# A change to a kernel

A Trainium2 kernel in Tile. Each change is traced through the code before it is run; then its result is given, and at the end why.

## The inputs

The reference program's inputs, by name, type and shape:

~~~text
x: float32 [8, 256, 256]
ctx_1024: float32 [8, 77, 256]
mask_BxSxS2_bk1: bool [8, 256, 77]
L0_attn_w_attn: float32 [256, 768]
L0_attn_b_attn: float32 [768]
L0_attn_w_proj: float32 [256, 256]
L0_attn_b_proj: float32 [256]
L0_xattn_Wq: float32 [256, 1024]
L0_xattn_Wk: float32 [256, 1024]
L0_xattn_Wv: float32 [256, 1024]
L0_xattn_Wo: float32 [1024, 256]
L0_ffn_Wg: float32 [256, 8]
L0_ffn_W1: float32 [8, 256, 1024]
L0_ffn_b1: float32 [8, 1024]
L0_ffn_W2: float32 [8, 1024, 256]
L0_ffn_b2: float32 [8, 256]
L1_attn_W_attn: float32 [768, 256]
L1_attn_b_attn: float32 [768]
L1_attn_W_proj: float32 [256, 256]
L1_attn_b_proj: float32 [256]
L1_xattn_Wq: float32 [16, 256, 64]
L1_xattn_Wk: float32 [16, 256, 64]
L1_xattn_Wv: float32 [16, 256, 64]
L1_xattn_bq: float32 [16, 64]
L1_xattn_bk: float32 [16, 64]
L1_xattn_bv: float32 [16, 64]
L1_xattn_Wo: float32 [1024, 256]
L1_xattn_bo: float32 [256]
L1_ffn_router_w: float32 [8, 256]
L1_ffn_rg: float32 [8, 256, 1024]
L1_ffn_ru: float32 [8, 256, 1024]
L1_ffn_rd: float32 [8, 1024, 256]
L1_ffn_sg: float32 [256, 2048]
L1_ffn_su: float32 [256, 2048]
L1_ffn_sd: float32 [2048, 256]
L2_attn_W_qkv: float32 [768, 256]
L2_attn_proj: float32 [16, 16, 128]
L2_attn_W_out: float32 [256, 256]
L2_attn_b_out: float32 [256]
L2_xattn_q_w: float32 [256, 256]
L2_xattn_q_b: float32 [256]
L2_xattn_kv_w: float32 [512, 256]
L2_xattn_kv_b: float32 [512]
L2_xattn_qn_w: float32 [16]
L2_xattn_qn_b: float32 [16]
L2_xattn_kn_w: float32 [16]
L2_xattn_kn_b: float32 [16]
L2_xattn_out_w: float32 [256, 256]
L2_xattn_out_b: float32 [256]
L2_ffn_router_w: float32 [256, 14]
L2_ffn_rms_w: float32 [14, 256]
L2_ffn_w1: float32 [14, 256, 512]
L2_ffn_w2: float32 [14, 512, 256]
L2_ffn_rms_w_s: float32 [2, 256]
L2_ffn_w1_s: float32 [2, 256, 512]
L2_ffn_w2_s: float32 [2, 512, 256]
L3_attn_rms_w: float32 [256]
L3_attn_in_proj_w: float32 [1288, 256]
L3_attn_conv_w: float32 [768, 4]
L3_attn_conv_b: float32 [768]
L3_attn_dt_bias: float32 [8]
L3_attn_A_log: float32 [8]
L3_attn_Dp: float32 [8]
L3_attn_norm_w: float32 [512]
L3_attn_out_proj_w: float32 [256, 512]
L3_xattn_Wq: float32 [256, 256]
L3_xattn_bq: float32 [256]
L3_xattn_Wk: float32 [256, 256]
L3_xattn_bk: float32 [256]
L3_xattn_Wv: float32 [256, 256]
L3_xattn_bv: float32 [256]
L3_xattn_Wp: float32 [256, 256]
L3_xattn_bp: float32 [256]
L3_ffn_W_exp: float32 [256, 1024]
L3_ffn_b_exp: float32 [1024]
L3_ffn_up_weights: float32 [10, 512, 2, 2]
L3_ffn_up_bias: float32 [1024]
L3_ffn_down_weights: float32 [10, 512, 2, 2]
L3_ffn_W_con: float32 [1024, 256]
L3_ffn_b_con: float32 [256]
L3_ffn_down_bias: float32 [256]
~~~

## The kernel

This version passes the check below. Parts that the changes do not touch are left out, as marked.

~~~python
import math
from contextlib import ExitStack
import concourse.bass as bass
import concourse.tile as tile
from concourse import mybir
from concourse.masks import make_identity
F32 = mybir.dt.float32
BF = mybir.dt.bfloat16
I32 = mybir.dt.int32
I8 = mybir.dt.int8
U32 = mybir.dt.uint32
U8 = mybir.dt.uint8
# ... lines 13 to 17 left out
P = 128
NB = 8
# ... lines 20 to 22 left out
NBLK = 4
H = 16
SC = 77
# ... lines 26 to 40 left out
NFM = _n
# ... lines 42 to 50 left out
class Build:
# ... lines 52 to 56 left out
        self.const = pool("const")
        self.xp = pool("xp", 2)
        self.wp = pool("wp", 5)
# ... lines 60 to 66 left out
        self.XT = [None] * NBLK
# ... lines 68 to 72 left out
        self.slots = {}
# ... lines 74 to 87 left out
        while any(local for _, local in self.todo):
# ... lines 89 to 97 left out
    def t(self, pool, shape, tag, dt=F32, bufs=None):
        self.n += 1
        return pool.tile(list(shape), dt, tag=tag, name=f"{tag}_{self.n}", **({} if bufs is None else {"bufs": bufs}))
# ... lines 101 to 120 left out
    def fm(self, name):
        at, w = FM[name]
        return self.fmt[:, at : at + w]
# ... lines 124 to 129 left out
    def row(self, name):
        r, at, w = ROWS[name]
        return self.rows(r)[:, at : at + w]
# ... lines 133 to 143 left out
        self.ident = self.t(c, [P, P], "ident")
# ... lines 145 to 160 left out
        self.triu = self.t(c, [P, P], "triu")
# ... lines 162 to 180 left out
        ps = self.ps()
# ... lines 182 to 189 left out
    def norm(self, i, r, square=False):
        nc = self.nc
        st = self.t(self.sm, [P, 6], "st")
# ... lines 193 to 225 left out
        rows = src.shape[0]
        ps = self.ps()
# ... lines 228 to 230 left out
    def pow2(self, pool, m, tag, below=1.0 - 2.0**-24, bufs=None):
        nc = self.nc
        sh = [P, m.shape[1]]
# ... lines 234 to 252 left out
    def quant_w(self, pool, w1, loaded, n, more=None, behind=None):
        nc = self.nc
        WT, W = loaded
        m = self.t(pool, [P, n], "wm")
        ins = self.absmax(m, WT)
        if behind is not None:
            self.after(ins.ins, [behind.ins])
        p1, _ = self.pow2(pool, m, "wa")
        p1b, r1b = self.bf(pool, p1, "ws"), self.bf(pool, self.inverse(pool, p1, -1, "wi"), "wr")
        for at in range(0, n, 4):
# ... lines 263 to 269 left out
        p2, _ = self.pow2(pool, m, "wb")
# ... lines 271 to 280 left out
        for at in range(0, n, 4):
# ... lines 282 to 291 left out
        ps = self.ps()
# ... lines 293 to 296 left out
    def quant_x(self, pool, w1, m, tag):
        nc = self.nc
        p1, _ = self.pow2(pool, m, tag + "a")
# ... lines 300 to 303 left out
        ps = self.ps()
        self.to_row(ps, r1b)
        nc.vector.tensor_copy(R, ps[:, :D])
        def four(pool, x, out):
# ... lines 308 to 312 left out
            p2, _ = self.pow2(pool, m2, "xb")
# ... lines 314 to 332 left out
    def l0_attn(self):
        nc, a = self.nc, self.a
        pair = lambda name, n: (
            self.load_w(a[f"L0_attn_w_{name}T"], n, D), self.load_w(a[f"L0_attn_w_{name}"], 2, n * P)
        )
        with ExitStack() as ctx:
            w1 = ctx.enter_context(self.tc.tile_pool(name="l0a1", bufs=1))
            loaded = pair("attn", 6)
            row = self.rows(0)
            self.later_loads()
            with self.tc.tile_pool(name="l0aw", bufs=1) as ww:
# ... lines 344 to 347 left out
                ):
                    pb = self.psb()
                    A = self.t(ww, [P, 4, 4, 4, 8], f"sel{n}", BF)
# ... lines 351 to 357 left out
                    src = pb[:, : 4 * P].rearrange("p (g n) -> p g n", g=4)
# ... lines 359 to 386 left out
            st = {}
            def quants(blk):
                yield from four(w2, lambda i: self.X[4 * blk + i], XQ[blk])
            def qkv(b):
# ... lines 391 to 410 left out
                k1, _ = self.pow2(w2, mk, "k1")
# ... lines 412 to 417 left out
                f1, _ = self.pow2(w2, mf, "f1")
# ... lines 419 to 438 left out
                k2_, _ = self.pow2(w2, m2, "k2")
# ... lines 440 to 462 left out
                f2, _ = self.pow2(w2, m4, "f2", bufs=4)
# ... lines 464 to 672 left out
            for s in range(NB + 2):
                A = sums(s) if s < NB else none
                Q = qkv(s + 1) if s + 1 < NB else none
                X = quants(s // 2 + 1) if s % 2 == 0 and s // 2 + 1 < NBLK else none
                C, E = (columns(s - 1), by_query(s - 1)) if 0 <= s - 1 < NB else (none, none)
# ... lines 678 to 707 left out
    def cross64(self, pre, bias, mask, row, route):
        nc, a = self.nc, self.a
        with ExitStack() as ctx:
# ... lines 711 to 716 left out
            Wo = self.load_w(a[pre + "_Wo"], 8, 256)
# ... lines 718 to 758 left out
            def weights(b, qT):
                Pt = []
                for t in range(2):
# ... lines 762 to 765 left out
                    for hf in range(2):
                        two = [self.ps()[:, : 4 * SC].rearrange("p (h s) -> p h s", h=4) for par in range(2)]
# ... lines 768 to 777 left out
                        for par in range(2):
# ... lines 779 to 781 left out
                            src = psv
                            if mask is not None:
# ... lines 784 to 789 left out
                                src = po
# ... lines 791 to 858 left out
        for at in range(0, n, 8 * P):
# ... lines 860 to 864 left out
        for at in range((U0 * 256, m, U2 * 256)[kind], m, 8 * P):
# ... lines 866 to 869 left out
        self.slots[kind] = (xg, eo, zeroed)
    def after(self, ins, others):
        info = mybir.DependencyInfo(mybir.DependencyClass.Sync, mybir.DependencyReason.DATA)
        for o in others:
            self.tc.add_manual_dep(ins, o.name, info, reason="rows of the same table")
    def scatter(self, xg, slots, i, x):
        key = f"slots{self.n_slot_sets}"
        for k in range(2):
            ins = self.nc.gpsimd.indirect_dma_start(
# ... lines 879 to 882 left out
            ).ins
            if self.scattered:
                self.tc.declare_no_dep(ins, group=key, reason="different rows")
            self.tc.add_to_no_dep_group(key, ins)
            self.after(ins, self.zeroed)
            self.scattered.append(ins)
    def fetch(self, pool, j, table, rows, nf, nb):
# ... lines 890 to 900 left out
        if 2 * n1 > 2048:
            W1, W2 = (get(self.t(self.wp, [P, 2048], "w"), n) for n in ("_W1t", "_W2t"))
        else:
            w = get(self.t(self.wp, [P, 2048], "w"), "_Wt")
# ... lines 905 to 911 left out
    def fetch_x(self, pool, j, route):
        gx = [self.t(pool, [P, D], f"gx{t}", bufs=4) for t in range(2)]
        for t in range(2):
            self.after(self.gather(gx[t], route.xg, route.rows[:, t, j : j + 1]).ins, self.scattered)
        return gx
    def turned(self, pool, gx, more, scale):
        nc = self.nc
        gT = self.t(pool, [P, 2, 256], "gT")
        ps = self.ps()
        for k in range(2):
            for t in range(2):
                nc.tensor.transpose(
                    ps[:, k * 256 + t * P : k * 256 + (t + 1) * P], gx[t][:, k * P : (k + 1) * P], self.ident
# ... lines 925 to 931 left out
    def routed_tiles(self, px, pool, usual, n, route, *how):
        used = []
        def each(j):
            how[-1](j)
            if j == 2:
                used.append(self.nc.values_load(route.used[0:1, 0:1], min_val=NT * P // 128, max_val=n))
# ... lines 938 to 940 left out
    def some_tiles(self, px, pool, start, n, route, table, nf, nb, func, scale, bias, each):
# ... lines 942 to 950 left out
        for j in range(start, n):
# ... lines 952 to 962 left out
                    nc.scalar.activation(hT[:, f : f + 2, :], ps.rearrange("p (m n) -> p m n", m=2), func)
            if j + 1 < n:
                gT = self.turned(px, xs[j + 1], experts[j + 1][2], scale)
            ps = self.ps()
# ... lines 967 to 973 stand in the diff
            each(j)
    def l0_ffn(self, route):
        nc, a = self.nc, self.a
        with ExitStack() as ctx:
# ... lines 978 to 990 left out
            def each(j):
                if j == 1:
                    route.places()
                if j == 3:
                    comb = route.combined(w1)
                    for i in range(0, NT, 4):
                        ps = self.ps()
                        for k in range(4):
                            nc.tensor.transpose(ps[:8, k * P : (k + 1) * P], comb[:, i + k, :], self.ident)
# ... lines 1000 to 1006 left out
    def expert(self, pool, XT, W1, W2, nf, func, src, acc, comb, e, bias, last, W3=None, between=None, blocks=NBLK):
        nc = self.nc
        for blk in range(blocks):
# ... lines 1010 to 1012 left out
            for f in range(nf):
                ps = self.ps()
                self.mm(ps, [(W1[:, k, f * P : (f + 1) * P], XT[blk][:, k, :]) for k in range(2)])
                nc.scalar.activation(hT[:, f, :], ps, func, **({"bias": bias(f)} if bias else {}))
                if W3 is not None:
                    ps = self.ps()
                    self.mm(ps, [(W3[:, k, f * P : (f + 1) * P], XT[blk][:, k, :]) for k in range(2)])
                    nc.vector.tensor_tensor(hT[:, f, :], hT[:, f, :], ps, ALU.mult)
            for t in range(4):
                i = 4 * blk + t
                ps = self.ps()
                self.mm(ps[:, :D], [(hT[:, f, t * P : (t + 1) * P], W2[:, f, :]) for f in range(nf)])
                if comb is None:
                    nc.vector.tensor_tensor(acc[i], ps[:, :D], src[i], ALU.add)
                else:
                    nc.vector.scalar_tensor_tensor(acc[i], ps[:, :D], comb[:, i, e : e + 1], src[i], ALU.mult, ALU.add)
# ... lines 1029 to 1032 left out
    def combine(self, pool, hot, vals, E):
        out = []
        for k in range(2):
            o = self.t(pool, [P, NT, E], f"comb{k}")
            self.nc.vector.tensor_tensor(o, hot[k], vals[:, :, k : k + 1].to_broadcast([P, NT, E]), ALU.mult)
            out.append(o)
        self.nc.vector.tensor_tensor(out[0], out[0], out[1], ALU.add)
        return out[0]
    def l1_attn(self):
        nc, a = self.nc, self.a
        with ExitStack() as ctx:
# ... lines 1044 to 1049 left out
            bk, bq = self.fm("l1_bk"), self.fm("l1_bq")
            mxps, vps = [], []
            for n in range(2):
                mxps.append([self.t(w1, [P, 4, 4, 32], f"mxp{n}{t}") for t in range(2)])
# ... lines 1054 to 1058 left out
                vps.append(v)
            rows = [slice(32 * j, 32 * j + 32) for j in range(4)]
            many = lambda m, n: m.unsqueeze(1).to_broadcast([P, n, m.shape[1]])
# ... lines 1062 to 1122 left out
            def weights(q2, k):
# ... lines 1124 to 1168 left out
    def heads_out(self, b, oT, W, row, pool, eps=None, route=None):
# ... lines 1170 to 1187 left out
    def project(self, b, both, W, row, pool, route=None):
# ... lines 1189 to 1255 left out
    def l1_rest(self, hT):
        nc = self.nc
        Wg, Wu, Wd = self.l1w
        XT = self.XT[NBLK - 1]
# ... lines 1260 to 1275 left out
    def l2_attn(self):
        nc, a = self.nc, self.a
        with ExitStack() as ctx:
# ... lines 1279 to 1282 left out
            Wo = w[:, 1536:].rearrange("p (k n) -> p k n", k=2)
# ... lines 1284 to 1286 left out
            def fill(n):
                for _ in range(n):
                    next(rest, None)
# ... lines 1290 to 1397 left out
        rows, n = v.shape[:2]
# ... lines 1399 to 1404 left out
        rows, n = v.shape
# ... lines 1406 to 1409 left out
        for _ in range(3):
# ... lines 1411 to 1416 left out
        rows = q.shape[0]
# ... lines 1418 to 1422 left out
    def l2_keys(self, pool):
# ... lines 1424 to 1432 left out
        row = self.rows(2)
# ... lines 1434 to 1438 left out
        for n, at in enumerate(list(range(0, NC, P)) + [None]):
# ... lines 1440 to 1458 left out
    def l2_xattn(self, route):
        nc, a = self.nc, self.a
        with ExitStack() as ctx:
# ... lines 1462 to 1496 left out
            def queries(b):
# ... lines 1498 to 1514 left out
                nc.vector.tensor_tensor(
                    q.rearrange("p t h d -> p (t h) d"), ps.rearrange("p (n d) -> p n d", d=16),
                    r.unsqueeze(2).to_broadcast([P, 32, 16]), ALU.mult,
                )
                return q, v
            def rotated(b, q, v):
                qp = qpad[b % 3][:, :, :, :16]
                over = lambda t: t.unsqueeze(2).to_broadcast([P, 2, H] + list(t.shape[2:]))
                u1, u2 = (self.t(w2, [P, 512], n).rearrange("p (t h d) -> p t h d", t=2, h=H) for n in ("sq", "u2"))
                for u in range(2):
                    nc.gpsimd.tensor_tensor(
                        u2[:, :, :, u::2], q[:, :, :, 1 - u :: 2], over(other[:, :, :, u]), ALU.mult
                    )
                flat = lambda t: t.rearrange("p t d u -> p t (d u)")
                nc.vector.tensor_tensor(u1, q, over(flat(own)), ALU.mult)
                nc.vector.tensor_tensor(u1, u1, over(flat(more)), ALU.add)
                nc.gpsimd.tensor_tensor(qp, u1, u2, ALU.add)
                return qpad[b % 3], v
            def shift(b, qp, between=None):
# ... lines 1534 to 1537 left out
                tiles = [slice(t * P, (t + 1) * P) for t in range(2)]
# ... lines 1539 to 1550 left out
                for t, c in enumerate(tiles):
                    pt = self.ps().rearrange("p (g s) -> p g s", g=4)
                    for g in range(4):
                        nc.tensor.transpose(pt[:, g, :], mxps[t][:, g].rearrange("p j d -> p (j d)"), self.ident)
                    nc.vector.tensor_tensor(qT[:, :, c], pt, qT[:, :, c], ALU.add)
                return qT
            def weights(b, q2):
                e = []
                for gp in range(2):
# ... lines 1560 to 1567 left out
                    for j in range(4):
                        nc.scalar.activation(o[:, j], ps[j], AF.Exp, scale=0.25)
                    e.append(o)
# ... lines 1571 to 1587 left out
            ahead.append(rotated(1, *begun))
            for b in range(NB):
                e, v = weights(b, q2), ahead[0][1]
# ... lines 1591 to 1597 left out
                if b + 2 < NB:
                    ahead.append(rotated(b + 2, *begun))
                self.tick()
            self.settle_local()
    def l2_shared(self, pool, blk, r):
        nc = self.nc
        ps = self.ps()
        for t in range(4):
            i = 4 * blk + t
            nc.tensor.matmul(
# ... lines 1608 to 1614 stand in the diff
            W1 = w[:, :1024].rearrange("p (k n) -> p k n", k=2)
            W2 = w[:, 1024:].rearrange("p (f n) -> p f n", f=4)
            hT = self.t(pool, [P, 4, 512], "hTs")
            for f in range(4):
                ps = self.ps()
                self.mm(ps, [(W1[:, k, f * P : (f + 1) * P], xr[:, k, :]) for k in range(2)])
                nc.scalar.activation(hT[:, f, :], ps, AF.Silu)
                yield
            for t in range(4):
                x = self.X[4 * blk + t]
                ps = self.ps()
                self.mm(ps[:, :D], [(hT[:, f, t * P : (t + 1) * P], W2[:, f, :]) for f in range(4)])
                self.mark = nc.vector.tensor_tensor(x, ps[:, :D], x, ALU.add)
                yield
    def l2_ffn(self, route):
        nc, a = self.nc, self.a
        self.l2s = self.t(self.l2s_pool, [P, 2, 2048], "l2s")
        for n in range(2):
# ... lines 1633 to 1637 left out
            for k in range(2):
                c, v = 2 * n + k, self.l2s[:, n, 512 * k : 512 * k + 512]
                nc.gpsimd.tensor_scalar(v, v, self.fm("l2f_rw")[:, c : c + 1], 1.0, ALU.mult, ALU.mult)
        self.l2r = route.r
        with ExitStack() as ctx:
            px = ctx.enter_context(self.tc.tile_pool(name="l2f1", bufs=2))
            front = ExitStack()
            w4 = front.enter_context(self.tc.tile_pool(name="l2fh", bufs=2))
            first = self.l2_shared(w4, 0, route.r)
            for n in range(6):
                next(first)
# ... lines 1649 to 1652 left out
            def each(j):
                if j == -1:
                    for _ in first:
                        pass
                    for _ in self.l2_shared(w4, 1, route.r):
                        pass
                    front.close()
                    made["pool"] = ctx.enter_context(self.tc.tile_pool(name="l2f2", bufs=2))
                    made["prep"] = self.l3_prep(made["pool"])
                    return
# ... lines 1663 to 1672 stand in the diff
            w1 = ctx.enter_context(self.tc.tile_pool(name="l3a1", bufs=1))
            w2 = ctx.enter_context(self.tc.tile_pool(name="l3a2", bufs=2))
            Wi = a["L3_attn_Wi"]
            inner = ExitStack()
            w4 = inner.enter_context(self.tc.tile_pool(name="l3a4", bufs=1))
            def rest():
                keys, n, b = {}, 0, 0
                def key():
                    nonlocal b
                    if b < NB:
                        keys[b] = self.l3_keys(w4, b, Wkv, bkv, mask)
                        next(keys[b])
                        yield
                    if b:
                        for _ in keys.pop(b - 1):
# ... lines 1688 to 1690 left out
                for blk in (2, 3):
                    for _ in self.l2_shared(w4, blk, self.l2r):
                        yield
                        n += 1
                        if n >= 13 and n % 4 == 1:
                            yield from key()
                while b <= NB:
                    yield from key()
            more = rest()
# ... lines 1700 to 1731 stand in the diff
                (kvs[:, 272 * b : 272 * (b + 1)] if b < 7 else spare[:, :272]).rearrange("p (g n) -> p g n", g=2)
                for b in range(NB)
            ]
# ... lines 1735 to 1749 stand in the diff
                r = self.t(self.sm, [P, 4], "r4")
                self.rsqrt(r, self.ms[blk], 1.0, 1e-5)
                yield
                for t in range(4):
                    x = self.t(self.tmp, [P, D], "xb")
                    nc.gpsimd.tensor_scalar(x, self.X[4 * blk + t], r[:, t : t + 1], 1.0, ALU.mult, ALU.mult)
                    self.transpose_to(out[:, :, t * P : (t + 1) * P], x, 2)
                yield
                yield from steps(blk, out)
            def steps(blk, xr):
                bt = lambda t: t.unsqueeze(1).to_broadcast([P, 4, 8])
# ... lines 1761 to 1763 left out
                for i in range(4):
                    self.mm(ps[:, i, :], [(xr[:, k, i * P : (i + 1) * P], Wt[:, k, :]) for k in range(2)])
                nc.vector.tensor_tensor(z, ps, bt(self.row("l3_dtb")), ALU.add)
                nc.scalar.activation(u, z, AF.Abs)
                nc.scalar.activation(u, u, AF.Exp, scale=-1.0)
# ... lines 1769 to 1778 left out
                nc.vector.tensor_tensor(ad, dt, bt(na), ALU.mult)
                yield
                ps = self.ps()[:, :32].rearrange("p (i e) -> p i e", e=8)
                for i in range(4):
                    self.mm(
                        ps[:, i, :],
                        [(self.triu, ad[:, i, :])]
                        + ([(maskg[:, 1, :], ad[:, i - 1, :])] if i % 2 else []),
                    )
                nc.vector.tensor_copy(cs, ps)
                nc.vector.tensor_scalar(csp[:, :, :, :8], ps.unsqueeze(2).to_broadcast([P, 4, 4, 8]), -1.0, None, ALU.mult)
                yield
# ... lines 1791 to 1796 stand in the diff
                nc.gpsimd.memset(xp[:, :, 0:3], 0.0)
                for c in (4, 0, 2):
                    ps = self.ps()
                    for m in range(2):
                        self.mm(
                            ps[:, m * S : (m + 1) * S],
                            [(Wx[:, k, (c + m) * P : (c + m + 1) * P], xr[:, k, cols]) for k in range(2)],
# ... lines 1804 to 1808 left out
                for c in (4, 5, 0, 1, 2, 3):
                    o = cv[:, c, :]
                    nc.vector.tensor_scalar(
                        o, xp[:, c, 0:S], cw[:, 4 * c : 4 * c + 1], cb[:, c : c + 1], ALU.mult, ALU.add
                    )
                    for k in range(1, 4):
                        nc.vector.scalar_tensor_tensor(
                            o, xp[:, c, k : k + S], cw[:, 4 * c + k : 4 * c + k + 1], o, ALU.mult, ALU.add
# ... lines 1817 to 1819 left out
                for c in range(0, 4, 2):
                    ps = self.ps()
                    for m in range(2):
                        self.mm(
                            ps[:, m * S : (m + 1) * S],
                            [(Wz[:, k, (c + m) * P : (c + m + 1) * P], xr[:, k, cols]) for k in range(2)],
                        )
                    pz.append(ps)
# ... lines 1828 to 1831 left out
            def weights(b, cv, dt, cs, csT):
                t0 = 2 * (b % 2)
                ps = [self.ps().rearrange("p (n s) -> p n s", n=2) for j in range(4)]
                for n in range(2):
                    for j, r in enumerate(rows):
                        nc.tensor.matmul(
                            ps[j][:, n, :], sel[r, n, j, :], csT[r, t0 * P : t0 * P + S], start=True, stop=True
                        )
                E = [Es[(2 * b + n) % 3] for n in range(2)]
                for j in range(4):
                    for n in range(2):
                        h = 4 * n + j
                        for t, c in ((0, slice(0, S)), (1, slice(S, 384))):
# ... lines 1845 to 1848 left out
                                nc.vector.tensor_scalar(o, i, at, 0.0, ALU.add, ALU.max)
                self.tick()
                G = self.t(w3, [P, 384], "G")
                ps = self.ps()
# ... lines 1853 to 1859 stand in the diff
                xd = xds[b % 2]
                for t in range(2):
                    ps = self.ps()
                    for c in range(4):
                        nc.tensor.transpose(ps[:, c * P : (c + 1) * P], cv[:, c, t * P : (t + 1) * P], self.ident)
                    nc.vector.tensor_tensor(
                        xd[:, t],
                        ps.rearrange("p (h d) -> p h d", h=8),
                        dt[:, t0 + t, :].unsqueeze(2).to_broadcast([P, 8, 64]),
                        ALU.mult,
# ... lines 1870 to 1875 stand in the diff
                for c in range(4):
                    if c % 2 == 0:
                        ps = self.ps().rearrange("p (m s) -> p m s", m=2)
                    for t in range(2):
# ... lines 1880 to 1885 left out
                    nc.vector.scalar_tensor_tensor(
                        y[:, c, :], cv[:, c, :], dp[:, c : c + 1], ps[:, c % 2, :], ALU.mult, ALU.add
# ... lines 1888 to 1894 left out
                for t in range(2):
                    self.mm(p2[:, t : t + 1], [(sq[:, c, t * P : (t + 1) * P], onec) for c in range(4)])
# ... lines 1897 to 1900 left out
                for t in range(2):
# ... lines 1902 to 1904 left out
                    ps = self.ps()
                    self.mm(ps[:, :D], [(y[:, c, t * P : (t + 1) * P], Wo[:, c, :]) for c in range(4)])
                    r = self.t(self.tmp, [P, D], "res")
                    nc.vector.scalar_tensor_tensor(r, ps[:, :D], r2[:, t : t + 1], x2, ALU.mult, ALU.add)
# ... lines 1909 to 1916 stand in the diff
                pass
            inner.close()
            room.append(slot())
            w3 = ctx.enter_context(self.tc.tile_pool(name="l3a3", bufs=2))
            free = self.l2s.rearrange("p n c -> p (n c)")
            Es = [free[:, 1536 * n : 1536 * (n + 1)].rearrange("p (j c) -> p j c", j=4) for n in range(2)]
            Es.append(self.t(w3, [P, 4, 384], "E", bufs=1))
            xds = [free[:, 3072:].rearrange("p (t h d) -> p t h d", t=2, h=8), self.t(w3, [P, 2, 8, 64], "xd", bufs=1)]
            following = iter(())
            for b in range(NB):
                blk = b // 2
                if b % 2 == 0 and blk + 1 < NBLK:
                    following = block(blk + 1)
                    next(following)
                self.tick()
                E, xd = weights(b, cv, *sts[blk])
                last = (b, cv, zs, E, xd)
                if b + 1 < NB:
                    if b % 2:
                        for _ in following:
                            pass
                    cv, zs = inputs(b + 1, xrs[(b + 1) // 2])
                    next(following, None)
# ... lines 1940 to 1942 left out
    def head_softmax(self, q, n):
        nc = self.nc
        rows = q.shape[0]
        bc = lambda t: t.unsqueeze(2).to_broadcast([rows, n, 16])
# ... lines 1947 to 1949 left out
        nc.scalar.activation(q, q, AF.Exp)
# ... lines 1951 to 1954 left out
    def head_mask(self, blk):
        nc = self.nc
        nc.gpsimd.memset(blk, 1.0)
        for base, cm, st in ((0, 1, -16), (15, -1, 16)):
            nc.gpsimd.affine_select(
                out=blk, in_=blk, compare_op=ALU.is_ge, fill=0.0, base=base, pattern=[[st, 8], [0, 16]], channel_multiplier=cm
            )
        return blk
    def l3_keys(self, pool, b, W, bkv, blk):
# ... lines 1964 to 1966 left out
        ps = self.ps()
# ... lines 1968 to 1972 left out
        ps = self.ps()
        for g in range(2):
# ... lines 1975 to 1978 left out
            nc.vector.tensor_tensor(kvs[:, g, :P], pg[:, :P], blk.rearrange("p h d -> p (h d)"), ALU.mult)
            nc.vector.tensor_scalar(kvs[:, g, P:], blk[:, :, 0], pg[:, P : P + 1], None, ALU.mult)
    def l3_xattn(self):
        nc, a = self.nc, self.a
        with ExitStack() as ctx:
            w2 = ctx.enter_context(self.tc.tile_pool(name="l3x2", bufs=2))
            W = self.load_w(a["L3_xattn_W"], 2, 1024)
            def queries(b):
# ... lines 1987 to 1990 left out
                nc.vector.tensor_tensor(
                    q,
                    ps.rearrange("p (t n) -> p t n", t=2),
                    self.row("l3x_bq").unsqueeze(1).to_broadcast([P, 2, D]),
# ... lines 1995 to 1998 left out
            def rest(b, q):
                yield
                kvs, qTs = self.kvss[b], []
                for t in range(2):
                    qT = self.t(w2, [P, 2, P], f"qT{t}")
                    self.transpose_to(qT, q[:, t, :], 2)
                    qTs.append(qT)
                yield
                both = []
                for t in range(2):
# ... lines 2009 to 2014 left out
                    for g in range(2):
                        nc.vector.tensor_tensor(
                            o[:, g * P : (g + 1) * P].rearrange("p (h d) -> p h d", h=8),
                            ps[:, g, :P].rearrange("p (h d) -> p h d", h=8),
                            z[:, g, :].unsqueeze(2).to_broadcast([P, 8, 16]),
# ... lines 2020 to 2022 left out
                    both.append(o)
                yield
                yield from self.project(b, both, W[:, :, 768:1024], "l3x_bp", w2)
# ... lines 2026 to 2030 left out
    def l3_hold(self):
        if self.l3w is not None:
            return False
        pool = self.late()
# ... lines 2035 to 2040 stand in the diff
        up, bu, wd = self.l3w
        U = self.t(pool, [P, 8, D + 1], "l3u", bufs=1)
        nc.sync.dma_start(U, a["L3_ffn_We"].rearrange("(k p) n -> p k n", p=P))
# ... lines 2044 to 2076 stand in the diff
                for q in range(4):
                    b0 = (q // d) * 2 * d + q % d
                    A, B = y[:, b0, :], y[:, b0 + d, :]
# ... lines 2080 to 2086 stand in the diff
                    if q % 2:
                        yield
        def apply(y):
            for k in range(8):
                ps = self.ps()
# ... lines 2092 to 2100 stand in the diff
                ps = self.ps()
                for m in range(4):
                    nc.tensor.transpose(ps[:, m * P : (m + 1) * P], U[:, f + m, k * P : (k + 1) * P], self.ident)
# ... lines 2104 to 2112 stand in the diff
        with ExitStack() as ctx:
            w1 = ctx.enter_context(self.tc.tile_pool(name="l3f1", bufs=1))
            w2 = ctx.enter_context(self.tc.tile_pool(name="l3f2", bufs=2))
            up, bu, wd = self.l3w
            bias = self.t(w1, [P, D], "bias")
            nc.vector.tensor_tensor(bias, self.row("l3f_bc"), self.row("l3f_bd"), ALU.add)
# ... lines 2119 to 2121 left out
            self.expert(w2, self.XT, up, wd, 8, AF.Gelu, acc, acc, None, 0, lambda f: bu[:, f : f + 1], True)
# ... lines 2123 to 2128 left out
class Routing:
    def __init__(self, g, kind):
        self.g, self.kind, nc = g, kind, g.nc
        E = self.E = 14 if kind == 2 else 8
        if g.keep is None:
            c = g.keep = g.open_keep()
            g.upper = g.t(c, [P, P], "upper", BF)
            nc.vector.tensor_tensor(g.upper, g.triu, g.ident, ALU.subtract)
            g.io = g.t(c, [P, 64], "io")
            nc.gpsimd.iota(g.io, pattern=[[1, 64]], base=0, channel_multiplier=0, allow_small_or_imprecise_dtypes=True)
        k, tag = g.keep, "rt"
        f = lambda name, sh, dt=F32: g.t(k, sh, name, dt)
# ... lines 2141 to 2146 left out
        self.to, self.src = f("rto", [P, 2, NT], I32), f("rsrc", [P, 2, NT], I32)
        self.wt, self.r = f("rwt", [P, 2, NT]), f("rr", [P, NT])
        self.before = f("rbefore", [P, NT + 1, 14], BF)[:, :, :E]
# ... lines 2150 to 2153 left out
        if kind == 1:
            self.spare = f("rspare", [P, 2, NT])
            nc.gpsimd.iota(
                self.spare, pattern=[[1, 2], [2 * P, NT]], base=E * CAP, channel_multiplier=2,
                allow_small_or_imprecise_dtypes=True,
            )
    def batch(self, b):
        g, nc, E, kind = self.g, self.g.nc, self.E, self.kind
        two = slice(2 * b, 2 * b + 2)
        f = lambda name, sh, dt=F32: g.t(g.keep, sh, name, dt, bufs=2)
        if kind:
            r = self.r[:, two]
# ... lines 2166 to 2175 left out
        ps = g.ps()[:, : 2 * E].rearrange("p (t e) -> p t e", t=2)
# ... lines 2177 to 2180 left out
        bc = lambda t: t.unsqueeze(2).to_broadcast([P, 2, E])
        if kind == 0:
            nc.vector.tensor_scalar(s, ps, -1.0, 87.0, ALU.mult, ALU.min)
            nc.scalar.activation(s, s, AF.Exp)
            nc.vector.tensor_scalar(s, s, 1.0, None, ALU.add)
            nc.vector.reciprocal(s, s)
        else:
# ... lines 2188 to 2192 left out
            nc.scalar.activation(s, s, AF.Exp)
# ... lines 2194 to 2200 left out
        nc.vector.tensor_copy(self.ixf[:, two, :], ix[:, :, 0:2])
        ch = self.ixf[:, two, :].rearrange("p t k -> p k t")
        hot = f("rhot", [P, 2, 2, 14])[:, :, :, :E]
        sel = f("rsel", [P, 2, 14], BF)[:, :, :E]
        for k in range(2):
            nc.vector.tensor_tensor(
                hot[:, k], g.io[:, :E].unsqueeze(1).to_broadcast([P, 2, E]), bc(ch[:, k]), ALU.is_equal
# ... lines 2208 to 2215 left out
        ps = g.ps()[:, : 2 * E].rearrange("p (t e) -> p t e", t=2)
# ... lines 2217 to 2248 left out
    def tables(self, n):
# ... lines 2250 to 2252 left out
        ps = g.ps()[:, :E]
# ... lines 2254 to 2263 left out
        low = f("tm3", [P, 14 * 14])[:, : E * E].rearrange("p (e m) -> p e m", e=E)
# ... lines 2265 to 2274 left out
        sh = [P, n, E]
# ... lines 2276 to 2290 left out
        nc.gpsimd.iota(part, pattern=[[0, 1]], base=0, channel_multiplier=1, allow_small_or_imprecise_dtypes=True)
        nc.vector.tensor_tensor(fj, io[:, :n], fj, ALU.subtract)
        nc.vector.tensor_scalar(fj, fj, 256.0, part, ALU.mult, ALU.add)
        self.rows = f("trows", [P, 2, 29], I32)[:, :, :n]
        at = f("tat", [P, 29])[:, :n]
# ... lines 2296 to 2381 left out
def layout(inp):
    import numpy as np
    g = {k: np.asarray(v) for k, v in inp.items()}
    T = lambda w: np.ascontiguousarray(w.T)
    cols = lambda v: np.ascontiguousarray(v.reshape(-1, P).T)
    def pad16(w):
        o = np.zeros(w.shape[:-1] + (16, 32), w.dtype)
        o[..., :16] = w.reshape(w.shape[:-1] + (16, 16))
        return o.reshape(w.shape[:-1] + (512,))
    fm = np.zeros((P, NFM), np.float32)
    def put(name, v):
        at, w = FM[name]
        assert v.shape == (P, w), (name, v.shape)
        fm[:, at : at + w] = v
    b1 = g["L1_attn_b_attn"]
    put("l1_bq", cols(pad16(b1[:256])))
    bk = pad16(b1[256:512])
    bk[16::32] = 1.0
    put("l1_bk", cols(bk))
    for n in "qkv":
        put(f"l1x_b{n}", cols(g[f"L1_xattn_b{n}"].reshape(-1)))
    put("l2f_rw", cols(g["L2_ffn_rms_w_s"].reshape(-1)))
    put("l3_rw", cols(g["L3_attn_rms_w"]))
    put("l3_nw", cols(g["L3_attn_norm_w"]))
    put("l3_cw", np.ascontiguousarray(g["L3_attn_conv_w"].reshape(6, P, 4).transpose(1, 0, 2).reshape(P, 24)))
    put("l3_cb", cols(g["L3_attn_conv_b"]))
    put("l3f_ub", cols(g["L3_ffn_up_bias"]))
    put("l3_dpc", cols(np.repeat(g["L3_attn_Dp"], 64)))
    rows = np.zeros((NROW, ROWW), np.float32)
    def putr(name, v):
        r, at, w = ROWS[name]
        rows[r, at : at + w] = v
    order = np.arange(256).reshape(4, 2, 2, 16).transpose(1, 0, 2, 3).reshape(-1)
    order = np.concatenate([order, 256 + order, np.arange(512, 768)])
    putr("l0_ba", g["L0_attn_b_attn"][order])
# ... lines 2417 to 2424 left out
    putr("l2x_qn", np.concatenate([g["L2_xattn_qn_w"], g["L2_xattn_qn_b"]]))
    putr("l2x_kn", np.concatenate([g["L2_xattn_kn_w"], g["L2_xattn_kn_b"]]))
    putr("l3_dtb", g["L3_attn_dt_bias"])
    putr("l3_al", g["L3_attn_A_log"])
# ... lines 2429 to 2432 left out
    putr("l3x_bkv", np.concatenate([g["L3_xattn_bk"], g["L3_xattn_bv"]]))
    putr("l3x_bp", g["L3_xattn_bp"])
    inv = np.float32(1.0) / np.float32(10000.0) ** (np.arange(0, 16, 2, dtype=np.float32) / np.float32(16))
    ang = np.arange(S, dtype=np.float32)[:, None] * inv[None, :]
    rope = np.stack([np.cos(ang), np.sin(ang)], 1).astype(np.float32)
    o = {
        "x": g["x"],
        "ctxT": T(g["ctx_1024"].reshape(NC, D)),
        "mask": g["mask_BxSxS2_bk1"],
        "fm": fm,
# ... lines 2443 to 2452 left out
    for n in ("q", "k", "v"):
        o[f"L1_xattn_W{n}"] = np.ascontiguousarray(g[f"L1_xattn_W{n}"].transpose(1, 0, 2).reshape(D, 1024))
    def table(*ws):
        part = lambda w: w.reshape(w.shape[0], -1, P, w.shape[-1]).transpose(0, 2, 1, 3).reshape(w.shape[0] * P, -1)
        return np.ascontiguousarray(np.concatenate([part(w) for w in ws], 1))
# ... lines 2458 to 2462 left out
    o["L0_attn_w_attn"] = np.ascontiguousarray(g["L0_attn_w_attn"][:, order])
# ... lines 2464 to 2466 left out
    o["L1_attn_Wqk"] = np.concatenate([pad16(w[:, :256]), pad16(w[:, 256:512])], 1)
    o["L1_attn_Wv"] = np.ascontiguousarray(w[:, 512:])
# ... lines 2469 to 2471 left out
    pj = np.zeros((4, 2, 16, 2, 2, 128), np.float32)
    for h in range(H):
        pj[h % 8 // 2, h % 2, :, h // 8, h % 2, :] = g["L2_attn_proj"][h]
    o["L2_attn_pj"] = pj.reshape(P, 2, 2, 128)
    o["L2_attn_Wo"] = T(g["L2_attn_W_out"])
    o["L2_xattn_W"] = np.concatenate([T(g["L2_xattn_q_w"]), T(g["L2_xattn_kv_w"]), T(g["L2_xattn_out_w"])], 1)
    o["L3_attn_Wi"] = T(g["L3_attn_in_proj_w"])
    o["L3_attn_Wo"] = T(g["L3_attn_out_proj_w"])
    o["L3_xattn_W"] = np.concatenate([T(g[f"L3_xattn_W{n}"]) for n in "qkvp"], 1)
# ... lines 2481 to 2488 stand in the diff
    import numpy as np
    from concourse.bass_utils import run_bass_kernel_spmd
    arrays = {f"in_{n}": np.ascontiguousarray(v) for n, v in layout(inputs).items()}
    nc = bacc.Bacc("TRN2", target_bir_lowering=False, num_devices=1)
    a = {
        n[3:]: nc.dram_tensor(n, v.shape, mybir.dt.from_np(v.dtype), kind="ExternalInput").ap()
# ... lines 2495 to 2501 left out
~~~

## The check

Each version is built for the chip and then run in the instruction-level simulator with its race detector on. The run must end, and the outputs must be finite and agree with the reference within bounds. A version can fail by a data race, a semaphore race, a deadlock, NaN or inf, wrong values, a read of memory that it has not written, or a refusal by the build. The simulator fills memory that was never written with NaN and refuses most reads of bytes that still belong to an earlier tile. Tile gives a tile its slot at its first write; tiles of one tag take their slots in the order in which the code first writes them, while other ready work may be reordered; a deadlock over slots is found when the kernel is built.

## Change 1, to the kernel above

~~~diff
--- before.py
+++ after.py
@@ -967,7 +967,7 @@
             for t in range(2):
                 self.mm(ps[:, t * D : (t + 1) * D], [(hT[:, f, t * P : (t + 1) * P], W2[:, f, :]) for f in range(nf)])
             y = self.t(pool, [P, 2, D], "y", bufs=2)
-            nc.vector.tensor_copy(y, ps.rearrange("p (t n) -> p t n", t=2))
+            self.tile_end = nc.vector.tensor_copy(y, ps.rearrange("p (t n) -> p t n", t=2))
             nc.sync.dma_start(route.eo[j * 256 : (j + 1) * 256, :].rearrange("(t p) c -> p t c", p=P), y)
             xs[j + 3] = fetch_x(j + 3)
             experts[j + 2] = fetch(j + 2)
@@ -1608,7 +1608,7 @@
                 ps[:, t * P : (t + 1) * P], r[:, i : i + 1].to_broadcast([P, P]), self.ident, start=True, stop=True
             )
         xr = self.t(pool, [P, 2, 512], "xrs")
-        nc.vector.tensor_tensor(xr, self.XT[blk], ps.unsqueeze(1).to_broadcast([P, 2, 512]), ALU.mult)
+        self.mark = nc.vector.tensor_tensor(xr, self.XT[blk], ps.unsqueeze(1).to_broadcast([P, 2, 512]), ALU.mult)
         yield
         for n in range(2):
             w = self.l2s[:, n, :]
@@ -1663,10 +1663,25 @@
                 if j == 1:
                     route.places()
                 next(made["prep"], None)
+                if j == 6:
+                    self.l3_weights()
             self.routed_tiles(px, lambda: made["pool"], U2, N2, route, "L2_ffn", 4, 2, AF.Silu, True, False, each)
             for _ in made["prep"]:
                 pass
             self.pending = route
+    def l3_weights(self):
+        nc, Wi = self.nc, self.a["L3_attn_Wi"]
+        two, wx = (self.t(self.wp, [P, 2048], "w") for _ in range(2))
+        Wz = two[:, :1024].rearrange("p (k n) -> p k n", k=2)
+        Wo = two[:, 1024:].rearrange("p (k n) -> p k n", k=4)
+        Wx = wx[:, :1536].rearrange("p (k n) -> p k n", k=2)
+        Wt = self.l3wt
+        for w, src in ((Wx, Wi[:, 512:1280]), (Wz, Wi[:, :512]), (Wo, self.a["L3_attn_Wo"]), (Wt, Wi[:, 1280:])):
+            nc.sync.dma_start(w, src.rearrange("(k p) n -> p k n", p=P))
+        for w, name, n in ((Wz, "l3_rw", 2), (Wx, "l3_rw", 2), (Wt, "l3_rw", 2), (Wo, "l3_nw", 4)):
+            for k in range(n):
+                nc.gpsimd.tensor_scalar(w[:, k, :], w[:, k, :], self.fm(name)[:, k : k + 1], 1.0, ALU.mult, ALU.mult)
+        self.l3wts = Wz, Wx, Wo, wx
     def l3_attn(self):
         nc, a = self.nc, self.a
         with ExitStack() as ctx:
@@ -1700,32 +1715,13 @@
             def fill(n):
                 for _ in range(n):
                     next(more, None)
-            fill(8)
+            fill(1)
             self.collect(self.pending, self.mark)
+            fill(7)
             bkv = self.row("l3x_bkv")
             slot = lambda: self.t(self.wp, [P, 2048], "w")
-            two = slot()
-            Wz = two[:, :1024].rearrange("p (k n) -> p k n", k=2)
-            Wo = two[:, 1024:].rearrange("p (k n) -> p k n", k=4)
-            wx = slot()
-            Wx = wx[:, :1536].rearrange("p (k n) -> p k n", k=2)
-            for w, src in ((Wx, Wi[:, 512:1280]), (Wz, Wi[:, :512]), (Wo, a["L3_attn_Wo"])):
-                nc.sync.dma_start(w, src.rearrange("(k p) n -> p k n", p=P))
-            Wt = self.t(w1, [P, 2, 8], "Wt")
-            nc.sync.dma_start(Wt, Wi[:, 1280:].rearrange("(k p) n -> p k n", p=P))
-            for w, name, n in ((Wz, "l3_rw", 2), (Wx, "l3_rw", 2), (Wt, "l3_rw", 2), (Wo, "l3_nw", 4)):
-                for k in range(n):
-                    nc.gpsimd.tensor_scalar(w[:, k, :], w[:, k, :], self.fm(name)[:, k : k + 1], 1.0, ALU.mult, ALU.mult)
-            maskg = self.t(w1, [P, 3, P], "maskg")
-            nc.gpsimd.memset(maskg, 1.0)
-            for n in (0, 2):
-                nc.gpsimd.tensor_copy(maskg[:, n, :], self.triu)
-            sel = self.t(w1, [P, 2, 4, P], "sel")
-            nc.gpsimd.memset(sel, 0.0)
-            nc.gpsimd.affine_select(
-                out=sel, in_=sel, compare_op=ALU.not_equal, fill=1.0, base=0, pattern=[[-4, 2], [-33, 4], [0, P]],
-                channel_multiplier=1,
-            )
+            Wz, Wx, Wo, wx = self.l3wts
+            Wt = self.l3wt
             kvs = slot()
             spare = wx[:, 1536:]
             self.kvss = [
@@ -1735,15 +1731,7 @@
             Wkv = self.load_w(a["L3_xattn_W"], 2, 1024)
             mask = self.head_mask(spare[:, 272:400].rearrange("p (h d) -> p h d", h=8))
             room = [slot()]
-            onec = self.t(w1, [P, 1], "onec")
-            nc.vector.memset(onec, 1.0)
-            csp = self.t(w1, [P, 4, 4, 32], "csp")
-            nc.gpsimd.memset(csp, 0.0)
-            na = self.t(w1, [P, 8], "na")
-            nc.scalar.activation(na, self.row("l3_al"), AF.Exp)
-            nc.vector.tensor_scalar(na, na, -1.0, None, ALU.mult)
-            rows = [slice(32 * j, 32 * j + 32) for j in range(4)]
-            cw, cb, dp = self.fm("l3_cw"), self.fm("l3_cb"), self.fm("l3_dpc")
+            xrs, sts = {}, {}
             def block(blk):
                 self.need(2 * blk)
                 out = xrs[blk] = self.t(w2, [P, 2, 512], "xr")
@@ -1791,6 +1779,29 @@
                 csT = room[blk % 2][:, 6 * S :].rearrange("p (i s) -> p i s", i=4)
                 self.transpose_to(csT, csp.rearrange("p i j d -> p (i j d)"), 4)
                 sts[blk] = dt, cs, csT.rearrange("p i s -> p (i s)")
+            front = block(0)
+            for _ in range(2):
+                next(front)
+                fill(6)
+            onec = self.t(w1, [P, 1], "onec")
+            nc.vector.memset(onec, 1.0)
+            csp = self.t(w1, [P, 4, 4, 32], "csp")
+            nc.gpsimd.memset(csp, 0.0)
+            maskg = self.t(w1, [P, 3, P], "maskg")
+            nc.gpsimd.memset(maskg, 1.0)
+            for n in (0, 2):
+                nc.gpsimd.tensor_copy(maskg[:, n, :], self.triu)
+            sel = self.t(w1, [P, 2, 4, P], "sel")
+            nc.gpsimd.memset(sel, 0.0)
+            nc.gpsimd.affine_select(
+                out=sel, in_=sel, compare_op=ALU.not_equal, fill=1.0, base=0, pattern=[[-4, 2], [-33, 4], [0, P]],
+                channel_multiplier=1,
+            )
+            na = self.t(w1, [P, 8], "na")
+            nc.scalar.activation(na, self.row("l3_al"), AF.Exp)
+            nc.vector.tensor_scalar(na, na, -1.0, None, ALU.mult)
+            rows = [slice(32 * j, 32 * j + 32) for j in range(4)]
+            cw, cb, dp = self.fm("l3_cw"), self.fm("l3_cb"), self.fm("l3_dpc")
             def inputs(b, xr):
                 cols = slice((b % 2) * S, (b % 2 + 1) * S)
                 xp = self.t(w2, [P, 6, S + 3], "xpad")
@@ -1853,7 +1864,8 @@
                 self.mm(ps[:, :S], [(cv[:, 4, :P], cv[:, 5, :])])
                 self.mm(ps[:, S:384], [(cv[:, 4, P:], cv[:, 5, P:])])
                 nc.vector.tensor_tensor(G, ps[:, :384], maskg.rearrange("p n l -> p (n l)"), ALU.mult)
-                next(following, None)
+                if b % 2 == 0:
+                    next(following, None)
                 for n in range(2):
                     nc.scalar.activation(E[n], E[n], AF.Exp, scale=-1.0)
                 self.tick()
@@ -1870,6 +1882,8 @@
                     )
                 for n in range(2):
                     nc.vector.tensor_tensor(E[n], E[n], G.unsqueeze(1).to_broadcast([P, 4, 384]), ALU.mult)
+                if b % 2:
+                    next(following, None)
                 return E, xd
             def outputs(b, cv, zs, E, xd):
                 y = cv[:, :4, :]
@@ -1909,8 +1923,7 @@
                     self.norm(i, r)
                 yield
                 yield from self.put_both(b)
-            xrs, sts = {}, {}
-            for _ in block(0):
+            for _ in front:
                 fill(6)
             cv, zs = inputs(0, xrs[0])
             for _ in more:
@@ -2035,6 +2048,7 @@
         self.l3w = (
             self.t(pool, [P, 2, 1024], "l3up"), self.t(pool, [P, 8], "l3bu"), self.t(pool, [P, 8, D], "l3wd")
         )
+        self.l3wt = self.t(pool, [P, 2, 8], "l3wt")
         return True
     def l3_prep(self, pool):
         nc, a = self.nc, self.a
@@ -2044,33 +2058,26 @@
         nc.sync.dma_start(wd, a["L3_ffn_W_con"].rearrange("(k p) n -> p k n", p=P))
         hw = self.t(pool, [P, 2, 3, 4, 4], "l3hw", bufs=1)
         nc.sync.dma_start(hw, a["L3_ffn_high"])
-        def low(n, name):
-            A = self.t(pool, [P, 8, P], "l3a", bufs=1)
-            for k in range(8):
-                nc.gpsimd.tensor_copy(A[:, k, :], self.ident)
-            y = A.rearrange("p k n -> p (k n)")
-            for st in range(7):
-                s = 1 << st
-                w = [self.t(pool, [P, 2, 512], "bfw", bufs=2) for j in range(2)]
-                for j in range(2):
-                    nc.sync.dma_start(
-                        w[j].rearrange("p e n -> p (e n)"),
-                        a[f"L3_ffn_{name}"][st, 1024 * j : 1024 * (j + 1)].partition_broadcast(P),
-                    )
-                u1 = self.t(pool, [P, 512], "bf1", bufs=1)
-                u2 = self.t(pool, [P, 512], "bf2", bufs=1)
-                c = lambda t: t.rearrange("p (n s) -> p n s", s=s)
-                e = lambda i, j: c(w[j][:, i, :])
-                v = y.rearrange("p (n u s) -> p n u s", u=2, s=s)
-                B, C = v[:, :, 0, :], v[:, :, 1, :]
-                nc.vector.tensor_tensor(c(u1), B, e(0, 0), ALU.mult)
-                nc.vector.tensor_tensor(c(u2), B, e(1, 0), ALU.mult)
-                nc.vector.tensor_tensor(B, C, e(0, 1), ALU.mult)
-                nc.vector.tensor_tensor(B, B, c(u1), ALU.add)
-                nc.vector.tensor_tensor(c(u1), C, e(1, 1), ALU.mult)
-                nc.vector.tensor_tensor(C, c(u1), c(u2), ALU.add)
-                yield
-            self.l3low = A
+        def load(n):
+            self.l3lw = self.t(pool, [P, 2032], "l3lw", bufs=1)
+            nc.sync.dma_start(self.l3lw, a["L3_ffn_low"][n])
+        def low(n):
+            y, at = self.l3lw[:, :16], 16
+            for k in range(1, 7):
+                m = 1 << k
+                o = self.t(pool, [P, 1024], "l3a", bufs=1) if k == 6 else self.t(pool, [P, 512], f"l3g{k % 2}", bufs=1)
+                o = o[:, : 16 * m]
+                sh = [P, 8, m, 2] if n else [P, 8, 2, m]
+                v = lambda t: t.rearrange("p (b m u) -> p b m u" if n else "p (b u m) -> p b u m", b=8, u=2)
+                old = y.rearrange("p (b m) -> p b m", b=8)
+                op = nc.vector.tensor_tensor(
+                    v(o), (old.unsqueeze(3) if n else old.unsqueeze(2)).to_broadcast(sh), v(self.l3lw[:, at : at + 16 * m]),
+                    ALU.mult,
+                )
+                if k == 1:
+                    self.after(op.ins, [self.tile_end.ins])
+                y, at = o, at + 16 * m
+            self.l3low = y.rearrange("p (k n) -> p k n", k=8)
         def high(n, y, order):
             for st in order:
                 d = 1 << st
@@ -2080,7 +2087,9 @@
                     w = lambda i, j: hw[:, n, st, q, (2 * i + j if n == 0 else 2 * j + i) : (2 * i + j if n == 0 else 2 * j + i) + 1]
                     u1 = self.t(pool, [P, D + 1], "bh1")[:, : y.shape[2]]
                     u2 = self.t(pool, [P, D + 1], "bh2")[:, : y.shape[2]]
-                    nc.vector.tensor_scalar(u1, A, w(0, 0), None, ALU.mult)
+                    op = nc.vector.tensor_scalar(u1, A, w(0, 0), None, ALU.mult)
+                    if (st, q) == (order[0], 0):
+                        self.after(op.ins, [self.tile_end.ins])
                     nc.vector.tensor_scalar(u2, A, w(1, 0), None, ALU.mult)
                     nc.vector.scalar_tensor_tensor(A, B, w(0, 1), u1, ALU.mult, ALU.add)
                     nc.vector.scalar_tensor_tensor(B, B, w(1, 1), u2, ALU.mult, ALU.add)
@@ -2092,9 +2101,16 @@
                 n = y.shape[2]
                 self.mm(ps[:, :n], [(self.l3low[:, k, :], y[:, k, :])])
                 self.copy(y[:, k, :], ps[:, :n])
-        yield from low(0, "up")
-        apply(U)
+                if k % 4 == 3:
+                    yield
+        load(0)
         yield
+        yield
+        yield from high(1, wd, (2, 1, 0))
+        low(0)
+        yield
+        yield from apply(U)
+        load(1)
         yield from high(0, U, (0, 1, 2))
         for k in range(2):
             for f in range(0, 8, 4):
@@ -2104,9 +2120,9 @@
                 self.copy(up[:, k, f * P : (f + 4) * P], ps)
         nc.vector.tensor_tensor(bu, U[:, :, D], self.fm("l3f_ub"), ALU.add)
         yield
-        yield from high(1, wd, (2, 1, 0))
-        yield from low(1, "dn")
-        apply(wd)
+        low(1)
+        yield
+        yield from apply(wd)
     def l3_ffn(self):
         nc = self.nc
         self.l3_hold()
@@ -2481,8 +2497,21 @@
     o["L3_ffn_We"] = np.concatenate([T(g["L3_ffn_W_exp"]), g["L3_ffn_b_exp"].reshape(1024, 1)], 1)
     high = np.stack([g["L3_ffn_up_weights"][7:], g["L3_ffn_down_weights"][7:]])
     o["L3_ffn_high"] = np.ascontiguousarray(high.reshape(2, 3, 4, P, 4).transpose(3, 0, 1, 2, 4))
-    o["L3_ffn_up"] = np.ascontiguousarray(g["L3_ffn_up_weights"].transpose(0, 3, 2, 1).reshape(10, 4 * 512))
-    o["L3_ffn_dn"] = np.ascontiguousarray(g["L3_ffn_down_weights"].transpose(0, 2, 3, 1).reshape(10, 4 * 512))
+    row = np.arange(P)[:, None, None]
+    block = np.arange(8)[None, :, None]
+    low = []
+    for name, down in (("up", 0), ("down", 1)):
+        w = g[f"L3_ffn_{name}_weights"]
+        cols = []
+        for st in reversed(range(7)) if down else range(7):
+            m = np.arange(2 << (6 - st if down else st))[None, None, :] * (1 << st if down else 1)
+            done, left = (row, m) if down else (m, row)
+            s = 1 << st
+            pair = 64 * block + (left >> (st + 1)) * s + done % s
+            o_, i_ = np.broadcast_arrays(done >> st & 1, left >> st & 1)
+            cols.append(w[st, pair, o_, i_].reshape(P, -1))
+        low.append(np.concatenate(cols, 1))
+    o["L3_ffn_low"] = np.stack(low)
     return o
 def kernel(**inputs):
     import concourse.bacc as bacc
~~~

### Trace

**Step 1, hunks in order.**
- `some_tiles`: the vector copy into `y` is kept as `self.tile_end`.
- `l2_shared`: the `xr` multiply also sets `self.mark`.
- `l2_ffn.each`: at `j == 6` it calls the new `l3_weights`, which takes two tiles of tag "w" in `wp` (5 buffers) and fills `self.l3wt`.
- `l3_attn` head: `fill(1)`, `collect`, `fill(7)`; weights come from `self.l3wts`; constants move below `block`; `xrs, sts` move up.
- `front = block(0)` is advanced twice; then `onec`, `csp`, `maskg`, `sel`, `na`, `rows`, `cw` are made.
- `weights`: `next(following, None)` moves later for odd `b`.
- `l3_hold`: new tile "l3wt" [P,2,8].
- `l3_prep`: `low` becomes an expansion over `l3lw` [P,2032], "l3g0/1", "l3a"; two manual dependencies; new order.
- `layout`: one `L3_ffn_low` replaces `L3_ffn_up` and `L3_ffn_dn`.

**Step 2, `tile_end`.** Is it set before use? The first `next(made["prep"], None)` comes at j=0, after tile 0 set it, and only runs loads. Later uses take `.ins`, as `quant_w` does with `behind.ins`. Each dependency points from a later instruction to an earlier one, so it makes no cycle by itself.

Could the last `tile_end` lie inside a conditional? Counting yields: two, six from `high(1, ...)`, one, two from `apply`, six from `high(0, ...)`, one; so `low(1)` runs on the 19th `next`, j=18. If `U2` is at least 19, every user sees an unconditional tile. `U2` is left out, as are lines 938 to 940. The table width of 29 fits fourteen experts with about 293 rows each, two 256-row tiles apiece, so a usual count below 19 looks unlikely. This stays open but small.

**Step 3, `mark`.** `fill(1)` runs `l2_shared(w4, 2, ...)` to its first yield, so `self.mark` is the `xr` multiply of block 2. `collect(self.pending, self.mark)` is left out. Before, `fill(8)` covered one yield, four in the hidden layer and three additions; block 3 and the rest of block 2 already came after `collect`. Updates of `self.X` are tracked by Tile in program order, and additions may come in either order. No new ordering of a different sort is asked for.

**Step 4, slots of "w".** Do the early tiles starve the experts? For L2, nf=4 and nb=2 give 1024 + 1024 columns if `n1` is one half; then one "w" tile per expert. At j=6 `fetch(8)` has been traced, so 6, 7, 8 occupy three slots, and 4 and 5 are past their matmuls. First writes go `wx`, then `two`: five of five. At j=7 `fetch(9)` needs a slot, and expert 6 has been consumed. At any later j the live set is j, j+1, j+2 in three slots.

In `l3_attn`, `kvs`, `Wkv` (if `load_w` draws from `wp`) and `room[0]` take the three that the experts leave. `room.append(slot())` gets the slot of `Wkv` after the keys are finished. Total demand is the former one. No cycle forms.

**Step 5, contents of the early weights.** `self.l3wt` is made in `l3_hold`; `l3_prep` has already unpacked `self.l3w`, so it exists by j=6. Widths: Wi[:, 512:1280] is 768 columns by 2, or 1536; `Wz` 1024 and `Wo` 4×256 fill `two`. `spare` starts at 1536, outside `Wx`; 272 + 128 = 400 of its 512 columns are used. The Pool scaling operates on SBUF only, which that engine can reach. The tiles stay referenced until `l3_attn`, so they are not released.

**Step 6, `front`.** Does `block(0)` touch constants not yet made? First `next`: `need(0)`, `rsqrt`, yield. Second: four turns into `out`, yield. `steps`, with `Wt`, `na`, `csp`, `maskg`, begins only at the third, in `for _ in front`. By then all are defined and `csp` is zeroed. `xrs` and `sts` precede `block`. The `fill(6)` pairs reach n=20, so `key()` runs, but `Wkv`, `mask`, `kvss` and `bkv` are traced before. `rows`, `cw`, `dp` are read only in `inputs` and later.

**Step 7, `following`.** b=0: one `next` in the loop, one mid-`weights`, one after `inputs`. b=1: one at the end of `weights`, then the drain before `inputs(2)`. The generator is complete before `sts[1]` is read at b=2. At b=6 and 7 it is exhausted, and the default `None` covers that. The score tiles are consumed before the moved call, so it holds no PSUM tile across.

**Step 8, `low` by hand.** k=1: m=2, `o` has 32 columns, `y` has 16, table at 16..48. k=6: m=64, 1024 columns at 1008..2032. The sum 16+32+…+1024 is 2032, as allocated. "l3g1" serves k=1, 3, 5 (at most 512 columns), "l3g0" 2 and 4; each is read by the next level before its tag returns.

Up, stage `st`: output column bits below `st+1`, input row bits above; the new bit is the outer `u`, matching `unsqueeze(2)`. The entry is the unique path product, giving M[n,p] at [p,n], right for `lhsT`.

Down, stages 6 to 0: new bit innermost, matching `unsqueeze(3)`; entries multiply to (B6…B0)[p,n]. Is that the old matrix? The old loop applied transposed stages 0 to 6 to identity rows, giving (B0…B6)[p,n]. These differ.

**Step 9, which order is right.** With D = B9…B0, the folded weight is B0ᵀ…B9ᵀ times `wd`. `high(1, wd, (2, 1, 0))` applies B9ᵀ, B8ᵀ, B7ᵀ first, so low must apply B6ᵀ first and B0ᵀ last. The new table's transpose is B0ᵀ…B6ᵀ, exactly that, and it matches the increasing order that the up side uses. The old order did not fit, yet it passed; so the check is either insensitive here or the reference differs in a way not printed. The new order is the self-consistent one.

Indices: `pair` broadcasts to [P,8,m], `o_` and `i_` to [P,1,m]; the fancy index gives [P,8,m]. `cols` is rebound only after its last call.

**Step 10, reuse and space.** `load(1)` follows `low(0)` and `apply(U)`, so the single "l3lw" buffer is released by traced readers; "l3a" likewise before `low(1)`. Bytes: old 4096 + 8192 + 2048 + 2048 = 16384; new 8128 + 4096 + 2×2048 = 16320. The `late` pool grows by 64 bytes per partition, its total unseen. Operands of the multiplies are all SBUF float32.

**Step 11, weighing.** No certain fault was found. The riskiest new access is the read of the folded low table in `apply(wd)`, closed by `for st in reversed(range(7)) if down else range(7)` together with `old.unsqueeze(3)`. Left over are the difference from the old product, the unseen `U2`, and 64 bytes. The forecast is a pass.

Verdict before the run: it passes the check (chance of passing: 75 in 100).

### Result

The version deadlocked.

~~~text
DeadlockException: Deadlock detected!
Tile rows_6596_27939 (needed by I-27940, InstDMACopy from kernel.py::127) is waiting for a slot of tag 'rows' of pool 'const' (bufs=2); all of that tag's slots are held by rows_6059_25467, rows_6109_25642.
Tile w_5960_25034 (needed by I-25029, BassTileConditionalBlock from kernel.py::939) is waiting for a slot of tag 'w' of pool 'wp' (bufs=5); only 2 of that tag's slots are held (by w_5743_24143, w_5744_24144), but this control-flow block can't start until as many are free as its body uses.
If the tiles on a line above must be live at the same time, raise bufs= for their tag or give some of them another tag.
  line 2527, in kernel: with tile.TileContext(nc) as tc:
~~~

## Trying a fix

The conditional block I-25029, traced from line 939 and so likely in `routed_tiles`, uses tag "w" of `wp` (bufs=5). Only w_5743 and w_5744 are held, yet the block cannot start: its body needs more than the three slots left. Those two are likely `two` and `wx` of `l3_weights`, called at `j == 6`, before the block in program order. They live until `l3_attn` ends, which comes after the block, so neither side can yield. Step 4 counted live experts tile by tile and missed this demand at entry. The "rows" line (bufs=2) likely follows from it, its holders' readers being stuck behind the block. A repair can take the two tiles after the block. Raising bufs would cost 8 KiB a slot, with the space unseen.

~~~diff
--- before.py
+++ after.py
@@ -1664,7 +1664,6 @@
                     route.places()
                 next(made["prep"], None)
-                if j == 6:
-                    self.l3_weights()
             self.routed_tiles(px, lambda: made["pool"], U2, N2, route, "L2_ffn", 4, 2, AF.Silu, True, False, each)
+            self.l3_weights()
             for _ in made["prep"]:
                 pass
~~~

The block again meets `wp` without long-lived tiles, as in the passing kernel, and the two weight tiles take slots once it is done, still ahead of `l3_attn`. `kvs`, `Wkv` and `room` then bring the count to five as before. No space is added. What remains is a fault hidden behind this one: a "rows" cycle of its own, or a `tile_end` set inside the block and used by late preparation. A pass is likelier than not. Chance of passing: 73 in 100.

The patched version passed the check.

The pass confirms that the call before the block was the fault; the patch cures it for the check and was not run on a chip. Line 939 is one of the left-out lines 938 to 940 of `routed_tiles`, so the block's place is sure; what its body holds, and that `load_w` draws from `wp`, rest on left-out lines. "They live until `l3_attn` ends" is false of `wx`: its last quarter, `spare`, goes on in `self.kvss` to `l3_xattn`. The patch takes back the early place of the weight loads at `j == 6` and keeps the rest of the change.

## Why change 1 failed

The rule that decides here is the one in the message: this control-flow block "can't start until as many are free as its body uses". Tiles of that tag whose last readers come after the block must therefore leave it the free slots that it waits for at entry. Before the change `two = slot()` and `wx = slot()` stood in `l3_attn`, after the block, so program order protected these lines.

On a chip. The build stops while the instructions are being ordered, so no program exists and nothing reaches a chip.

The trace in hindsight. Step 4 went wrong. It found "the live set is j, j+1, j+2 in three slots" and concluded "No cycle forms" and "Total demand is the former one". The total is indeed unchanged, but the two slots were taken before the conditional instead of after it.

The printed code gave the clue: `routed_tiles` reads `self.nc.values_load(route.used[0:1, 0:1], ...)` at `j == 2` and receives both `usual` and `n`, so the tiles past `usual` likely depend on a runtime count. Tile schedules such a block as one unit. Step 2 itself raised the conditional, but only for `tile_end`; step 4 did not ask how many "w" slots the whole block needs. Step 11 then ranked a table read as riskiest and left slots out.

Step 8's sizes (sum 2032) recount correctly. Step 6's "n=20" is a miscount: `l2_shared` yields 17 times for each of two blocks and the yields inside `key` do not raise `n`, so after the 20 `next` calls up to the two `fill(6)` `n` is 17; its conclusion that `key()` runs only after its operands are traced still holds.

To carry over. When tiles hold pool slots across a control-flow block, compare the slots left free with what the block's whole body uses of that tag, not with the tiles live at one trip.
